# A change to a kernel

A Trainium2 kernel in raw Bass. Each change is traced through the code before it is run; then its result is given, and at the end why.

## The inputs

From the reference program:

~~~python
kernel_name = 'mk_sandwich_d2_jaxref_r4_6c1d9b'
~~~

The reference program's inputs, by name, type and shape:

~~~text
L0_attn_x: float32 [4, 1024, 256]
L0_attn_qkv_w: float32 [768, 256]
L0_attn_qkv_b: float32 [768]
L0_attn_out_w: float32 [256, 256]
L0_attn_out_b: float32 [256]
L0_ffn_W1: float32 [1024, 256]
L0_ffn_b1: float32 [1024]
L0_ffn_W2: float32 [256, 1024]
L0_ffn_b2: float32 [256]
L1_attn_Wq: float32 [1024, 256]
L1_attn_Wk: float32 [1024, 256]
L1_attn_Wv: float32 [1024, 256]
L1_attn_Wo: float32 [256, 1024]
L1_attn_Wg: float32 [1024, 256]
L1_attn_Wog: float32 [1024, 256]
L1_attn_Wd: float32 [16, 256]
L1_attn_bd: float32 [16]
L1_attn_norm_w: float32 [1024]
L1_ffn_gate_W: float32 [256, 8]
L1_ffn_W1: float32 [8, 256, 128]
L1_ffn_b1: float32 [8, 128]
L1_ffn_W2: float32 [8, 128, 256]
L1_ffn_b2: float32 [8, 256]
L1_ffn_Ws1: float32 [256, 128]
L1_ffn_bs1: float32 [128]
L1_ffn_Ws2: float32 [128, 256]
L1_ffn_bs2: float32 [256]
L1_ffn_route_scale: float32 []
~~~

## The kernel

This version passes the check below. Parts that the changes do not touch are left out, as marked.

~~~python
from contextlib import ExitStack
import numpy as np
import concourse.bass as bass
from concourse import mybir
F32 = mybir.dt.float32
F32R = mybir.dt.float32r
BF16 = mybir.dt.bfloat16
ALU = mybir.AluOpType
ACT = mybir.ActivationFunctionType
AX = mybir.AxisListType
P = 128
BATCH, SEQ, D = 4, 1024, 256
TOKENS = BATCH * SEQ
ST = 512
NT = ST // P
NST = TOKENS // ST
KD = D // P
LN_EPS = 1e-5
AH, AD = 16, 16
HG = 4
NG = AH // HG
NBG = BATCH * NG
KT = SEQ // P
QH = SEQ // ST
VW = 32
Q_PART = (0, 0, 1)
K_PART = (0, 1, 0)
STACK = len(Q_PART) * AD
ROWS = STACK + 2
HALF_PE = P // 2
FF = 4 * D
FT = FF // P
GH, GD = 16, 64
# ... lines 34 to 37 left out
class Steps:
    def __init__(self, per):
        self.per, self.base, self.k = per, 0, 0
# ... lines 41 to 49 left out
def runs(part):
    found = []
    for block, a in enumerate(part):
        if found and found[-1][1] + found[-1][2] == a:
            found[-1][2] += 1
        else:
            found.append([block, a, 1])
    return found
def over_supertiles(eng, body):
    body(0, 0, False)
    body(1, 1, False)
    with eng.Fori(1, NST // 2 - 1) as k:
# ... lines 62 to 65 left out
def first(i, n):
    return isinstance(i, int) and i < n
def wait_past(eng, sem, value):
    if not isinstance(value, int) or value > 0:
        eng.wait_ge(sem, value)
def tokens(x):
    return x.rearrange("(i n p) c -> i p n c", p=P, n=NT)
def row(x):
    return x.rearrange("(a c) -> a c", a=1).to_broadcast([P, x.shape[0]])
# ... lines 75 to 84 left out
def normalize_with(nc, dve, x, xn, mv, rs, rs_ready, rs_count, xn_ready):
    dve.wait_ge(rs_ready, rs_count)
# ... lines 87 to 89 left out
def normalize_tiles(nc, dve, x, xn, st, mv, rs, stats, s, rs_ready, rs_count, xn_ready):
    tile_stats(nc, dve, x, st, mv, rs, stats, s)
    normalize_with(nc, dve, x, xn, mv, rs, rs_ready, rs_count, xn_ready)
def inverse_root(nc, pool, rs, half, stats, count, rs_ready):
    pool.wait_ge(stats, count)
    nc.gpsimd.tensor_tensor(rs[:, 1, :], rs[:, 0, :], half[:, 0:rs.shape[2]], ALU.pow).then_inc(rs_ready, 1)
# ... lines 96 to 98 left out
def turn(nc, src, ps, ident, k):
    for n in range(NT):
        last = nc.tensor.transpose(ps[:, n * P:(n + 1) * P], src[:, n, k * P:(k + 1) * P], ident[:, :])
    return last
class Place:
    def __init__(self, nc, ctx, name):
        self.nc, self.ctx, self.name, self.taken = nc, ctx, name, []
        ctx.callback(self.clear)
    def clear(self):
        self.nc.clear_and_free_semaphores(self.taken)
        self.nc.all_engine_barrier()
    def sb(self, name, shape, dt=F32):
        return self.ctx.enter_context(self.nc.sbuf_tensor(f"{self.name}_sb_{name}", shape, dt))
    def ps(self, name, shape, dt=F32):
        return self.ctx.enter_context(self.nc.psum_tensor(f"{self.name}_ps_{name}", shape, dt))
    def sem(self, name):
        self.taken.append(self.nc.alloc_semaphore(f"{self.name}_{name}"))
# ... lines 116 to 122 stand in the diff
        whi, wlo = m.sb("whi", [P, KD, 3 * D], F32R), m.sb("wlo", [P, KD, 3 * D], F32R)
        ident = m.sb("ident", [P, P])
        b_in = m.sb("b_in", [P, 2 * KD])
        b_v = m.sb("b_v", [P, D])
        xin = m.sb("xin", [P, 2, NT, D])
        xn = m.sb("xn", [P, NT, D])
        xhi, xlo = m.sb("xhi", [P, 2, KD, ST], F32R), m.sb("xlo", [P, 2, KD, ST], F32R)
        st, mv, rs = m.sb("st", [P, NT, 6]), m.sb("mv", [P, NT, 2]), m.sb("rs", [P, 2, NT])
        half, half_set = m.sb("half", [P, NT]), m.sem("half_set")
        part = m.sb("part", [P, 2, 4, 2, ST], F32R)
        va = m.sb("va", [P, 2, NT, AH, VW])
# ... lines 134 to 136 left out
        ident_in, w_in, b_ready, x_in = m.sem("ident_in"), m.sem("w_in"), m.sem("b_in"), m.sems("x_in", 2)
# ... lines 138 to 140 left out
        rs_ready, va_set = m.sem("rs_ready"), m.sem("va_set")
        qk_done, v_done, v_taken = m.sem("qk_done"), m.sem("v_done"), m.sem("v_taken")
        hi_ready, lo_ready = m.sem("hi_ready"), m.sem("lo_ready")
        part_out, v_out = m.sems("part_out", 2), m.sems("v_out", 2)
        xv = tokens(x)
        PASSES = ((whi, xhi), (whi, xlo), (wlo, xhi))
        block = ctx.enter_context(nc.Block())
        @block.sync
        def _(sp):
            sp.dma_start(xin[:, 0, :, :], xv[0]).then_inc(x_in[0], 16)
            sp.dma_start(ident[:, :], ident_d).then_inc(ident_in, 16)
            for k in range(KD):
                sp.dma_start(w[:, k, :], w_t.rearrange("(k p) o -> p k o", p=P)[:, k, :]).then_inc(w_in, 16)
            sp.dma_start(b_in[:, :], bias_cols[:, 0:2 * KD]).then_inc(b_ready, 16)
# ... lines 155 to 160 stand in the diff
                for mt in range(4):
                    sp.wait_ge(lo_ready, 4 * i + mt + 1)
                    for g in range(2):
                        sp.dma_start(parts[mt // 2, i, 2 * (mt % 2) + g].rearrange("a c t -> c a t"),
                                     part[64 * g:64 * g + 64, u, mt, :, :].bitcast(F32)).then_inc(part_out[u], 16)
                sp.wait_ge(v_taken, 2 * (i + 1))
                for g in range(NG):
                    sp.dma_start(v_aug[i, g], va[:, u, :, HG * g:HG * (g + 1), :].rearrange("p n h c -> p n (h c)")
                                 ).then_inc(v_out[u], 16)
            over_supertiles(sp, body)
            for s in part_out:
                sp.wait_ge(s, 16 * 8 * NST // 2)
            for s in v_out:
                sp.wait_ge(s, 16 * NG * NST // 2)
        @block.vector
        def _(dve):
# ... lines 177 to 182 left out
            def normalize_x(i, u):
                if not first(i, 1):
                    dve.wait_ge(turned, KD * i)
                normalize_with(nc, dve, xin[:, u, :, :], xn, mv, rs, rs_ready, i + 1, xn_ready)
# ... lines 187 to 191 left out
            def low_part(i, u, mt):
                dve.wait_ge(hi_ready, 4 * i + mt + 1)
                nc.vector.scalar_tensor_tensor(part[:, u, mt, 1, :], psQ[:, mt, :], b_in[:, mt:mt + 1],
                                               part[:, u, mt, 0, :], ALU.add, ALU.subtract).then_inc(lo_ready, 1)
            def take_values(i, u, pair):
                dve.wait_ge(v_done, 2 * i + pair + 1)
                if pair == 0 and not first(i, 2):
                    dve.wait_ge(v_out[u], 8 * NG * (i - u))
                ns = slice(2 * pair, 2 * pair + 2)
                nc.vector.tensor_tensor(va[:, u, ns, :, 1:AD + 1],
                                        psV[:, ns, :].rearrange("p n (h d) -> p n h d", d=AD),
                                        b_v[:, :].rearrange("p (n h d) -> p n h d", n=1, d=AD).to_broadcast([P, 2, AH, AD]),
# ... lines 204 to 226 left out
        def _(pe):
            def turn_in(i):
# ... lines 229 to 231 left out
                for k in range(KD):
                    turn(nc, xn, psT[:, k, :], ident, k).then_inc(turned, 1)
            pe.wait_ge(ident_in, 16)
# ... lines 235 to 259 left out
        def _(act):
# ... lines 261 to 268 left out
            def body(i, u, last):
                for mt in range(4):
                    act.wait_ge(qk_done, 4 * i + mt + 1)
                    if mt == 0 and not first(i, 2):
                        act.wait_ge(part_out[u], 64 * (i - u))
                    nc.scalar.activation(part[:, u, mt, 0, :], psQ[:, mt, :], ACT.Identity,
                                         bias=b_in[:, mt:mt + 1]).then_inc(hi_ready, 1)
                if not last:
                    take_turned(i + 1, 1 - u)
            over_supertiles(act, body)
        @block.gpsimd
        def _(pool):
            minus_half(nc, pool, half, half_set)
            for u in range(2):
# ... lines 283 to 300 stand in the diff
        osb, rb, on = m.sb("osb", [P, QH, ST]), m.sb("rb", [P, QH, ST]), m.sb("on", [P, QH, ST])
        den, rden = m.sb("den", [P, QH, HG * NT]), m.sb("rden", [P, QH, HG * NT])
# ... lines 303 to 310 stand in the diff
        rows_ready, zero_set = m.sem("rows_ready"), m.sem("zero_set")
        osb_ready, den_in, rden_ready, rden_out, rb_in, on_ready, on_out = (
            m.sem(s) for s in ("osb_ready", "den_in", "rden_ready", "rden_out", "rb_in", "on_ready", "on_out"))
        TILES = HG * NT
# ... lines 315 to 322 stand in the diff
                body(0, g, False)
            with eng.Fori(1, BATCH - 1) as b:
                for g in range(NG):
                    body(b, g, False)
            for g in range(NG):
                body(BATCH - 1, g, g == NG - 1)
        def after(b, g):
# ... lines 330 to 406 stand in the diff
            def maxima(b, g, qh, tiles):
                u = unit(b, g, qh)
                for t in tiles:
                    r, c = 1 - t % 2, t // 2
                    dve.wait_ge(maxima_done, TILES * u + t + 1)
                    if t == 0 and not (isinstance(u, int) and u < 2):
                        dve.wait_ge(split, 2 * (u - 1))
# ... lines 414 to 423 stand in the diff
                for qh in range(QH):
                    start = isinstance(b, int) and b == 0 and g == 0 and qh == 0
# ... lines 426 to 436 stand in the diff
            reciprocal(2 * NBG - 1, 1)
        @block.tensor
        def _(pe):
            def maxima_half(b, g, qh, t, c):
                u = unit(b, g, qh)
                r, j, n = 1 - t % 2, t // 2 // NT, t // 2 % NT
                rs = slice(HALF_PE * r, HALF_PE * r + STACK)
                if c == 0:
                    wait_past(pe, maxima_taken, TILES * u + t - 1)
                mm = pe.matmul(psM[:, t % 2, c * ST:(c + 1) * ST], q[rs, g, qh, j, n * P:(n + 1) * P],
                               k[rs, g, j, c * ST:(c + 1) * ST], start=True, stop=True)
                if c == QH - 1:
                    mm.then_inc(maxima_done, 1)
            def ring_slot(pos):
                return (pos + 1) % 3
            def scores(b, g, qh, s, i, turning):
                u, pos = unit(b, g, qh), place(s, i, turning)
                r, j = ORDER[i] % 2, ORDER[i] // 2
                rs = slice(HALF_PE * r, HALF_PE * r + ROWS)
                e = HG * (KT * u + s) + i
# ... lines 457 to 459 left out
                    wait_past(pe, ring_taken, e - 1 if turning and s == TURN_AT and i < 2 else e - 2)
                pe.matmul(psS[:, ring_slot(pos), :], k[rs, g, j, s * P:(s + 1) * P], q[rs, g, qh, j, :],
                          start=True, stop=True).then_inc(ring_done, 1)
            def values(b, g, qh, s):
                u = unit(b, g, qh)
                pe.wait_ge(ring_taken, HG * (KT * u + s + 1))
                if s == 0:
# ... lines 467 to 473 stand in the diff
                pe.wait_ge(split, 2 * (u + 1))
                pe.transpose(psS[0:2 * TILES, slot, 0:P], mparts[:, :, :].bitcast(F32).rearrange("p a t -> p (a t)"),
                             ident[:, :]).then_inc(rows_turned, 1)
            pe.wait_ge(first_in[0], FIRST)
            for t in range(TILES):
                for c in range(QH):
                    maxima_half(0, 0, 0, t, c)
            pe.wait_ge(second_in[0], SECOND)
            for t in range(3):
                for c in range(QH):
                    maxima_half(0, 0, 1, t, c)
            pe.wait_ge(ident_in, 16)
            turn_rows(0, 0)
            for t in range(3, AHEAD):
                for c in range(QH):
                    maxima_half(0, 0, 1, t, c)
            def body(b, g, last):
                for qh in range(QH):
                    u = unit(b, g, qh)
                    start = isinstance(b, int) and b == 0 and g == 0 and qh == 0
# ... lines 494 to 501 stand in the diff
                            turn_rows(u + 1, ring_slot(HG * s))
                        if s == KT // 2 and not last:
                            if qh == 0:
                                pe.wait_ge(first_in[nxt2[1]], FIRST * (nxt2[0] + 1))
                            else:
                                pe.wait_ge(second_in[nxt2[1]], SECOND * (nxt2[0] + 1))
                        for i in range(HG):
                            scores(b, g, qh, s, i, not final)
                            t = AHEAD + 2 * s + i // 2
                            if t < TILES:
                                if not final:
# ... lines 513 to 530 stand in the diff
                if not (isinstance(u, int) and u < 2):
                    act.wait_ge(on_ready, u - 1)
                nc.scalar.copy(osb[:, w, :], psO[:, :]).then_inc(osb_ready, 1)
            def exponentials(u, s, i, turning):
# ... lines 535 to 542 stand in the diff
                for qh in range(QH):
                    u = unit(b, g, qh)
                    start = isinstance(b, int) and b == 0 and g == 0 and qh == 0
                    final = last and qh == 1
                    for s in range(KT):
                        if s == TURN_AT and not final:
# ... lines 549 to 563 stand in the diff
            pool.wait_ge(zero_set, 1)
            def split_maxima(b, g, qh):
                u = unit(b, g, qh)
                pool.wait_ge(maxima_taken, TILES * (u + 1))
                wait_past(pool, rows_turned, u)
                nc.gpsimd.tensor_tensor(mparts[:, 0, :], mx[:, qh, :], zero[:, :], ALU.add).then_inc(split, 1)
# ... lines 570 to 576 stand in the diff
            split_maxima(0, 0, 0)
            def body(b, g, last):
                for qh in range(QH):
                    start = isinstance(b, int) and b == 0 and g == 0 and qh == 0
                    if not (last and qh == 1):
                        split_maxima(*unit_after(b, g, qh))
                    if not start:
                        normalize(unit(b, g, qh) - 1, 1 - qh)
            over_pairs(pool, body)
            normalize(2 * NBG - 1, 1)
def phase_project_ffn(nc, x, att_t, wo_t, bo, w1_t, b1_cols, w2_t, b2, ident_d, x_out):
    with ExitStack() as ctx:
        m = Place(nc, ctx, "ffn")
        wo, b_o = m.sb("wo", [P, KD, D]), m.sb("b_o", [P, D])
        w1, w2 = m.sb("w1", [P, KD * FF]), m.sb("w2", [P, FT * D])
        t1, t2 = m.sb("t1", [P, KD, FF], F32R), m.sb("t2", [P, FT, D], F32R)
        wx = m.sb("wx", [P, FF * KD])
        part_sum, total = m.sb("part_sum", [P, 2, 65]), m.sb("total", [P, 2, 2])
        ones, ident = m.sb("ones", [P, P]), m.sb("ident", [P, P])
        b_h, b_y = m.sb("b_h", [P, FT]), m.sb("b_y", [P, D])
        half, half_set = m.sb("half", [P, NT]), m.sem("half_set")
# ... lines 598 to 612 left out
        first_in, const_in, w_in, x_in, a_in = m.sem("first_in"), m.sem("const_in"), m.sems("w_in", 2), m.sem("x_in"), m.sems("a_in", 2)
# ... lines 614 to 623 left out
        xo_ready, x_outd = m.sem("xo_ready"), m.sems("x_out", 2)
# ... lines 625 to 627 left out
        block = ctx.enter_context(nc.Block())
        @block.sync
        def _(sp):
            def attended(i, u):
                for k in range(KD):
                    sp.dma_start(aT[:, u, k, :],
                                 att_t[i, 2 * P * k:2 * P * (k + 1)].rearrange("(h w) t -> h w t", w=VW)[:, 1:AD + 1, :]
                                 ).then_inc(a_in[u], 16)
            attended(0, 0)
            sp.dma_start(ident[:, :], ident_d).then_inc(first_in, 16)
            sp.dma_start(wo[:, :, :], wo_t.rearrange("(k p) o -> p k o", p=P)).then_inc(first_in, 16)
            sp.dma_start(b_o[:, :], row(bo)).then_inc(first_in, 16)
# ... lines 640 to 649 left out
            def body(i, u, last):
                more = not (isinstance(i, int) and i >= NST - 2)
# ... lines 652 to 667 left out
        def _(dve):
# ... lines 669 to 726 left out
            dve.wait_ge(first_in, N_FIRST)
# ... lines 728 to 735 left out
            def take_y(i, pair):
# ... lines 737 to 740 left out
                nc.vector.tensor_tensor(y[:, tiles, :], psY[:, tiles, :],
                                        b_y[:, :].rearrange("p (n c) -> p n c", n=1).to_broadcast([P, 2, D]),
# ... lines 743 to 752 left out
            def body(i, u, last):
# ... lines 754 to 768 left out
                if not (isinstance(i, int) and i >= NST - 2):
# ... lines 770 to 780 left out
        def _(pe):
# ... lines 782 to 790 left out
            def turn_x(i):
# ... lines 792 to 794 left out
                for k in range(KD):
                    turn(nc, xn, psT[:, k, :], ident, k).then_inc(x_turned, 1)
# ... lines 797 to 808 left out
            def y_part(i, u, n, part):
                cols = slice(n * P, (n + 1) * P)
                if part == 0 and n % 2 == 0 and not first(i, 1):
                    pe.wait_ge(y_taken, 2 * (i - 1) + n // 2 + 1)
                for f in range(F2 * part, F2 * (part + 1)):
# ... lines 814 to 817 left out
                if part and n % 2:
                    mm.then_inc(y_done, 1)
            pe.wait_ge(first_in, N_FIRST)
# ... lines 821 to 827 left out
            def body(i, u, last):
                more = not (isinstance(i, int) and i >= NST - 2)
# ... lines 830 to 847 left out
            for n in range(NT):
                for part in range(2):
                    y_part(NST - 1, 1, n, part)
        @block.scalar
        def _(act):
# ... lines 853 to 869 left out
            def body(i, u, last):
                more = not (isinstance(i, int) and i >= NST - 2)
                for f in range(FT):
# ... lines 873 to 875 left out
                    nc.scalar.activation(h[:, f % 4, :], psH[:, f % 2, :], ACT.Gelu, bias=b_h[:, f:f + 1])
                    if f == 0 and not first(i, 2):
                        act.wait_ge(y_done, 2 * (i - 1))
                    nc.scalar.activation(hhi[:, u, f, :], psH[:, f % 2, :], ACT.Gelu,
                                         bias=b_h[:, f:f + 1]).then_inc(hhi_ready, 1)
# ... lines 881 to 885 left out
        def _(pool):
# ... lines 887 to 907 left out
            def body(i, u, last):
# ... lines 909 to 920 left out
                if not (isinstance(i, int) and i >= NST - 2):
# ... lines 922 to 926 left out
def phase_experts(nc, x, gate_w, w1, b1_cols, w2, b2, ws1, bs1_col, ws2, bs2, route_scale, ident_d, x_out):
    BIG = 3.0e38
    with ExitStack() as ctx:
        m = Place(nc, ctx, "moe")
# ... lines 931 to 936 left out
        ident = m.sb("ident", [P, P])
# ... lines 938 to 955 left out
        ident_in, const_in, w_in, x_in = m.sem("ident_in"), m.sem("const_in"), m.sems("w_in", 2), m.sems("x_in", 2)
        w_hi_ready, w_lo_ready = m.sem("w_hi_ready"), m.sem("w_lo_ready")
        stats, rs_ready, xn_ready = m.sem("stats"), m.sem("rs_ready"), m.sem("xn_ready")
# ... lines 959 to 965 left out
        xo_ready, x_outd = m.sem("xo_ready"), m.sems("x_out", 2)
# ... lines 967 to 970 left out
        block = ctx.enter_context(nc.Block())
        @block.sync
        def _(sp):
            sp.dma_start(xin[:, 0, :, :], xv[0]).then_inc(x_in[0], 16)
            sp.dma_start(ident[:, :], ident_d).then_inc(ident_in, 16)
# ... lines 976 to 979 left out
            sp.dma_start(r_scale[:, :], route_scale.to_broadcast([P, 1])).then_inc(const_in, 16)
# ... lines 981 to 987 left out
            def body(i, u, last):
# ... lines 989 to 991 left out
                if not (isinstance(i, int) and i >= NST - 2):
# ... lines 993 to 1001 left out
        def _(dve):
# ... lines 1003 to 1006 left out
            def pre(i, u):
# ... lines 1008 to 1011 left out
                normalize_tiles(nc, dve, xin[:, u, :, :], xn, st, mv, rs, stats, s, rs_ready, i + 1, xn_ready)
                s.end()
            def wide(a):
                return a[:, :].rearrange("p (n e) -> p n e", e=1).to_broadcast([P, NT, NE])
# ... lines 1016 to 1120 left out
        def _(pe):
            def turn_in(i, k):
# ... lines 1123 to 1129 left out
                turn(nc, xn, psX[k], ident, k).then_inc(turned, 1)
# ... lines 1131 to 1163 left out
            pe.wait_ge(ident_in, 16)
# ... lines 1165 to 1199 left out
        def _(act):
# ... lines 1201 to 1222 left out
            def body(i, u, last):
# ... lines 1224 to 1228 left out
                for e in range(E):
# ... lines 1230 to 1235 left out
                    nc.scalar.activation(hhi[:, u, e, :], psH[:, (e + u) % 2, :], ACT.Gelu,
                                         bias=b_h[:, e:e + 1]).then_inc(h_ready, 1)
# ... lines 1238 to 1281 left out
NC = NT
# ... lines 1283 to 1290 left out
def phase_gla(nc, x, wq_t, wk_t, wv_t, wg_t, wog_t, wo_t, wd_t, bd, norm_cols, ident_d, const, decay_rows, decay_exp,
              x_out):
    with ExitStack() as ctx:
# ... lines 1294 to 1297 left out
        ident, up_to, after = m.sb("ident", [P, P]), m.sb("up_to", [P, P]), m.sb("after", [P, P])
# ... lines 1299 to 1310 left out
        rows = m.sb("rows", [32 + GH, NC, P])
# ... lines 1312 to 1326 left out
        ident_in, const_in, w_in, x_in = m.sem("ident_in"), m.sem("const_in"), m.sem("w_in"), m.sems("x_in", 2)
        stage_in, w_hi_ready, w_lo_ready, xlo_ready = m.sems("stage_in", 2), m.sem("w_hi_ready"), m.sem("w_lo_ready"), m.sem("xlo_ready")
        const_set, wo_scaled, wd_hi_ready, wd_ready = m.sem("const_set"), m.sem("wo_scaled"), m.sem("wd_hi"), m.sem("wd_ready")
        stats, rs_ready, xn_ready, turned, xT_ready = (m.sem(s) for s in ("stats", "rs_ready", "xn_ready", "turned", "xT_ready"))
# ... lines 1331 to 1334 left out
        dm_in, eg_in = m.sems("dm_in", 2), m.sems("eg_in", 2)
# ... lines 1336 to 1356 left out
        def _(sp):
            sp.dma_start(xin[:, 0, :, :], xv[0]).then_inc(x_in[0], 16)
            sp.dma_start(ident[:, :], ident_d).then_inc(ident_in, 16)
# ... lines 1360 to 1374 left out
            def rows_to_dram(i, u):
                sp.wait_ge(g_row_ready, i + 1)
                sp.dma_start(decay_rows[u].rearrange("n h t -> h n t"), rows[0:GH, :, :]).then_inc(rows_out, 16)
                sp.wait_ge(e_row_ready, i + 1)
                for odd in range(2):
                    sp.dma_start(decay_exp[u, :, odd].rearrange("n j t -> j n t"),
                                 rows[32 + odd:32 + GH:2, :, :]).then_inc(rows_out, 16)
                sp.wait_ge(rows_out, ROWS_OUT * (i + 1))
            def load_decays(i, u, n):
# ... lines 1384 to 1390 left out
                for odd in range(2):
                    r = decay_exp[u, n, odd].rearrange("j t -> (j t)")
                    sp.dma_start(eg[GD * odd:GD * (odd + 1), n % 2, :, :].rearrange("p j t -> p (j t)"),
                                 r.rearrange("(a c) -> a c", a=1).to_broadcast([GD, J * P])).then_inc(eg_in[n % 2], 16)
# ... lines 1395 to 1415 left out
        def _(pe):
            def turn_in(i, k):
# ... lines 1418 to 1422 left out
                turn(nc, xn, psX_flat, ident, k).then_inc(turned, 1)
# ... lines 1424 to 1448 left out
            def values(i, u, n, h):
                c = NC * i + n
                pe.wait_ge(sig_ready if h == 0 else kg_ready, 2 * c + 2)
                project(h, wv, h, u, n, v_done)
# ... lines 1453 to 1459 left out
            def decay_inputs(i, u):
                pe.wait_ge(xlo_ready, KD * (i + 1))
                for n in range(NC):
                    for k in range(KD):
                        for p, (part, xp) in enumerate(PASSES):
                            mm = pe.matmul(psX[:, 0, n * GH:(n + 1) * GH], xp[:, u, k, n * P:(n + 1) * P],
                                           wd_parts[:, part, k, :], start=(k == 0 and p == 0),
# ... lines 1467 to 1483 left out
            def keys_turned(i, n, g):
# ... lines 1485 to 1493 left out
                for jj in range(4):
                    j = 4 * g + jj
                    mm = pe.transpose(psX[:, jj, :], kg[:, n % 2, j * P:(j + 1) * P], ident[:, :])
                mm.then_inc(kt_done, 1)
            def half_supertile(i, u, hf, c, turning):
                base = J * i + PAIRS * hf
                def pair(jp, w, done):
                    cols = slice(hf * HALF, (hf + 1) * HALF)
                    for j in (2 * jp, 2 * jp + 1):
                        for k in range(KD):
                            for p, (part, xp) in enumerate(PASSES):
                                mm = pe.matmul(psP[:, jp % 2, (j % 2) * HALF:(j % 2 + 1) * HALF],
                                               w[:, part, k, j * P:(j + 1) * P], xp[:, u, k, cols],
# ... lines 1507 to 1514 left out
                if c is not None:
# ... lines 1516 to 1524 left out
            def slot(i, u, n, last):
                c = NC * i + n
                ahead = not (last and n == NC - 1)
                nxt = after_slot(i, u, n)
# ... lines 1529 to 1576 left out
                if ahead:
                    gate(*nxt, 0)
# ... lines 1579 to 1583 left out
                if ahead:
                    key(*nxt, 0)
# ... lines 1586 to 1589 left out
                if ahead:
                    gate(*nxt, 1)
# ... lines 1592 to 1594 left out
                if ahead:
                    key(*nxt, 1)
                    keys_turned(nxt[0], nxt[2], 0)
                from_chunk(1)
                if ahead:
                    values(*nxt, 0)
                    keys_turned(nxt[0], nxt[2], 1)
                    values(*nxt, 1)
                if n % 2 and ahead:
                    half_supertile(nxt[0], nxt[1], nxt[2] // 2, c, n == 1 and not last)
            pe.wait_ge(ident_in, 16)
# ... lines 1606 to 1620 left out
            values(0, 0, 0, 0)
            keys_turned(0, 0, 0)
            values(0, 0, 0, 1)
# ... lines 1624 to 1634 left out
        def _(act):
# ... lines 1636 to 1652 left out
            def decay_exps(i, u, n, g):
# ... lines 1654 to 1656 left out
                for h in range(8 * g, 8 * g + 8):
                    done = nc.scalar.activation(dm[:, n % 2, h, :], dm[:, n % 2, h, :], ACT.Exp,
                                                bias=neg_g[:, u, n, h:h + 1])
                done.then_inc(dm_ready, 1)
            def softplus(i):
                act.wait_ge(z_ready, 2 * i + 2)
                nc.scalar.activation(zabs[:, :, :], zabs[:, :, :], ACT.Exp, scale=-1.0).then_inc(soft, 1)
                act.wait_ge(soft, 2 * i + 1)
                nc.scalar.activation(zabs[:, :, :], zabs[:, :, :], ACT.Ln, bias=1.0).then_inc(soft, 1)
            def take_columns(i, u):
# ... lines 1667 to 1670 left out
                nc.scalar.activation(to_end[:, u, :, :].rearrange("p n h -> p (n h)"), psX[:, 0, NC * GH:2 * NC * GH],
                                     ACT.Exp, scale=-1.0).then_inc(to_end_ready, 1)
            def take_rows(i):
# ... lines 1674 to 1676 left out
                nc.scalar.activation(rows[32:32 + GH, :, :], psX[0:GH, :, :], ACT.Exp, scale=-1.0).then_inc(e_row_ready, 1)
# ... lines 1678 to 1750 left out
        def _(dve):
# ... lines 1752 to 1757 left out
            def normalize_x(i, u):
                if not first(i, 1):
                    dve.wait_ge(turned, KD * i)
                normalize_with(nc, dve, xin[:, u, :, :], xn, mv, rs, rs_ready, i + 1, xn_ready)
# ... lines 1762 to 1788 left out
            def decay_logits(i):
                dve.wait_ge(z_done, i + 1)
                nc.vector.tensor_tensor(z[:, :, :], psX[:, 0, 0:NC * GH].rearrange("p (n h) -> p n h", h=GH),
                                        b_d[:, :].rearrange("p (n h) -> p n h", n=1).to_broadcast([P, NC, GH]),
# ... lines 1793 to 1808 left out
            def take_rows(i):
                dve.wait_ge(rows_done, i + 1)
                wait_past(dve, rows_out, 0 if first(i, 1) else ROWS_OUT * i)
                nc.vector.tensor_scalar(rows[0:GH, :, :], psX[0:GH, :, :], -1.0, None, ALU.mult).then_inc(g_row_ready, 1)
# ... lines 1813 to 1928 left out
        def _(pool):
# ... lines 1930 to 1935 left out
            def mask(i, n, g):
# ... lines 1937 to 1939 left out
                nc.gpsimd.tensor_tensor(dm[:, n % 2, hs, :], dm[:, n % 2, hs, :],
                                        masked[:, :].rearrange("p (h t) -> p h t", h=1).to_broadcast([P, 8, P]),
                                        ALU.add).then_inc(masked_ready, 1)
            def weigh_keys(i, u, n):
# ... lines 1944 to 1946 left out
                nc.gpsimd.tensor_tensor(kg[:, n % 2, :].rearrange("p (h d) -> p h d", d=GD),
                                        kg[:, n % 2, :].rearrange("p (h d) -> p h d", d=GD),
                                        to_end[:, u, n, :].rearrange("p (h d) -> p h d", d=1).to_broadcast([P, GH, GD]),
# ... lines 1950 to 1953 left out
            def slot(i, u, n, last):
# ... lines 1955 to 1962 left out
                nc.gpsimd.tensor_tensor(state[:, :, :], state[:, :, :], eg[:, n % 2, :, P - 1:P].to_broadcast([P, J, P]),
# ... lines 1964 to 1968 left out
                if n == 1 and not last:
                    inverse_root(nc, pool, rs, half, stats, LN * (i + 2), rs_ready)
# ... lines 1971 to 1980 left out
            inverse_root(nc, pool, rs, half, stats, LN, rs_ready)
# ... lines 1982 to 1984 left out
            nc.gpsimd.tensor_tensor(wo[:, :, :], wo[:, :, :],
                                    norm_w[:, :].rearrange("p (j c) -> p j c", c=1).to_broadcast([P, J, D]),
# ... lines 1987 to 1999 left out
def sandwich(nc, x, qkv_w_t, qkv_b, qkv_b_cols, out_w_t, out_b, ffn_w1_t, ffn_b1_cols, ffn_w2_t, ffn_b2,
             wq_t, wk_t, wv_t, wo_t, wg_t, wog_t, wd_t, bd, norm_cols,
             gate_w, moe_w1, moe_b1_cols, moe_w2, moe_b2, ws1, bs1_col, ws2, bs2, route_scale,
             ident, up_to, after, masked, out):
    def scratch(name, shape, dt=F32):
        return nc.dram_tensor(name, shape, dt, kind="Internal").ap()
    parts = scratch("qk_parts", [2, NST, NG, 2, HG * AD, ST])
    v_aug = scratch("values", [NST, NG, P, NT, HG * VW])
    dens, att_t = scratch("sums", [QH, HG * ST]), scratch("attended", [NST, NG * P, ST])
# ... lines 2009 to 2016 stand in the diff
    phase_experts(nc, x3, gate_w, moe_w1, moe_b1_cols, moe_w2, moe_b2, ws1, bs1_col, ws2, bs2, route_scale,
                  ident, out)
def kernel(**inputs):
    import concourse.bacc as bacc
    from concourse.bass_utils import run_bass_kernel_spmd
    a = {name: np.asarray(v) for name, v in inputs.items()}
    l0a, l0f, l1a, l1f = "L0_attn_", "L0_ffn_", "L1_attn_", "L1_ffn_"
    def columns(v):
        return v.reshape(-1, P).T
    def heads_in_turn(v):
        qk = v[:2 * D].reshape(2, NG, HG, AD, *v.shape[1:]).swapaxes(2, 3).reshape(2 * D, *v.shape[1:])
        return np.concatenate([qk, v[2 * D:]])
    laid_out = {
        "x": a[l0a + "x"].reshape(TOKENS, D),
        "qkv_w_t": heads_in_turn(a[l0a + "qkv_w"]).T,
        "qkv_b": a[l0a + "qkv_b"],
        "qkv_b_cols": columns(heads_in_turn(a[l0a + "qkv_b"])),
# ... lines 2034 to 2052 left out
        "ident": np.eye(P, dtype=np.float32),
# ... lines 2054 to 2064 left out
    return r.results[0]["out"].reshape(BATCH, SEQ, D)
~~~

## The check

Each version is built for the chip and then run in the instruction-level simulator with its race detector on. The run must end, and the outputs must be finite and agree with the reference within bounds. A version can fail by a data race, a semaphore race, a deadlock, NaN or inf, wrong values, a read of memory that it has not written, or a refusal by the build. The simulator fills memory that was never written with NaN and refuses most reads of bytes that still belong to an earlier tile. The race detector takes semaphore waits and drains, with what follows from them, as order. Queue order serves between TensorE's matmuls and transposes, except in the row-tile case below; on another engine it does not order a compute instruction's write after an earlier compute instruction's read, whatever the distance. It also counts as data races, when nothing orders them, two engines on one PSUM bank and 32-partition quadrant, reads included; two matmuls from different row tiles of one tiling mode into one bank and quadrant; and two Pool instructions in which different Q7 cores both read or both write the same 16 partitions, the cores being counted from each operand's start partition. A wait on an engine's compute instruction covers its earlier compute instructions. Most reads of SBUF or PSUM bytes last written under another tensor's name are refused, padding included.

## Change 1, to the kernel above

~~~diff
--- before.py
+++ after.py
@@ -116,7 +116,7 @@
         return self.taken[-1]
     def sems(self, name, n):
         return [self.sem(f"{name}{k}") for k in range(n)]
-def phase_qkv(nc, x, w_t, bias, bias_cols, ident_d, parts, v_aug):
+def phase_qkv(nc, x, w_t, bias, bias_cols, ident_d, parts, v_aug, stacks):
     with ExitStack() as ctx:
         m = Place(nc, ctx, "qkv")
         w = m.sb("w", [P, KD, 3 * D])
@@ -155,6 +155,12 @@
             sp.dma_start(b_v[:, :], row(bias[2 * D:3 * D])).then_inc(b_ready, 16)
             sp.dma_start(xin[:, 1, :, :], xv[1]).then_inc(x_in[1], 16)
             def body(i, u, last):
+                if isinstance(i, int) and i == NST - 2:
+                    for o in range(2):
+                        sp.wait_ge(part_out[o], 16 * 8)
+                        sp.wait_ge(v_out[o], 16 * NG)
+                    stacks.load_first(sp, 0, 0, True)
+                    stacks.load_second(sp, 0, 0)
                 if not (isinstance(i, int) and i >= NST - 2):
                     sp.wait_ge(xn_ready, NT * (i + 1))
                     sp.dma_start(xin[:, u, :, :], xv[i + 2]).then_inc(x_in[u], 16)
@@ -283,18 +289,53 @@
                 nc.gpsimd.memset(va[:, u, :, :, 0:1], 1.0).then_inc(va_set, 1)
                 nc.gpsimd.memset(va[:, u, :, :, AD + 1:VW], 0.0).then_inc(va_set, 1)
             inverse_root(nc, pool, rs, half, ln_step, LN, rs_ready)
+            pool.wait_ge(rs_ready, 1)
+            stacks.minus(nc.gpsimd, 0)
+            pool.wait_ge(stacks.minus_set[0], 2)
             def body(i, u, last):
                 if not last:
                     inverse_root(nc, pool, rs, half, ln_step, LN * (i + 2), rs_ready)
             over_supertiles(pool, body)
-def phase_attention(nc, parts, v_aug, ident_d, dens, att_t):
+class Stacks:
+    def __init__(self, m, parts, v_aug):
+        self.parts = parts.rearrange("t (b s) g a c x -> t b s g a c x", s=QH)
+        self.v_aug = v_aug.rearrange("(b s) g p n c -> b s g p n c", s=QH)
+        self.q = m.sb("q", [P, NG, QH, 2, ST], F32R)
+        self.k = m.sb("k", [P, NG, 2, SEQ], F32R)
+        self.v = m.sb("v", [P, NG, KT, HG * VW])
+        self.minus_set, self.first_in, self.second_in = m.sems("minus_set", NG), m.sems("first_in", NG), m.sems("second_in", NG)
+    FIRST = 16 * 2 * (len(runs(Q_PART)) + len(runs(K_PART)))
+    SECOND = 16 * (2 * len(runs(Q_PART)) + 1)
+    def minus(self, eng, g):
+        for r in range(2):
+            eng.memset(self.k[HALF_PE * r + 32:HALF_PE * (r + 1), g, :, :].bitcast(F32), -1.0).then_inc(self.minus_set[g], 1)
+    def load_queries(self, sp, b, qh, g, sem):
+        for blk, a, n in runs(Q_PART):
+            for r in range(2):
+                sp.dma_start(self.q[HALF_PE * r + AD * blk:HALF_PE * r + AD * (blk + n), g, qh, :, :].bitcast(F32),
+                             self.parts[0, b, qh, g, a:a + n].rearrange("a (c j r) t -> r (a c) j t", r=2, j=2)[r]
+                             ).then_inc(sem, 16)
+    def load_first(self, sp, b, g, fresh):
+        self.load_queries(sp, b, 0, g, self.first_in[g])
+        for blk, a, n in runs(K_PART):
+            if fresh and AD * (blk + n) > 32:
+                sp.wait_ge(self.minus_set[g], 2)
+            for r in range(2):
+                sp.dma_start(self.k[HALF_PE * r + AD * blk:HALF_PE * r + AD * (blk + n), g, :, :].bitcast(F32)
+                             .rearrange("p j (s t) -> p j s t", s=QH),
+                             self.parts[1, b, :, g, a:a + n].rearrange("s a (c j r) t -> r (a c) j s t", r=2, j=2)[r]
+                             ).then_inc(self.first_in[g], 16)
+    def load_second(self, sp, b, g):
+        self.load_queries(sp, b, 1, g, self.second_in[g])
+        sp.dma_start(self.v[:, g, :, :].rearrange("p (s n) c -> p s n c", s=QH),
+                     self.v_aug[b, :, g].rearrange("s p n c -> p s n c")).then_inc(self.second_in[g], 16)
+def phase_attention(nc, stacks, ident_d, dens, att_t):
     with ExitStack() as ctx:
         m = Place(nc, ctx, "att")
-        q = m.sb("q", [P, NG, QH, 2, ST], F32R)
-        k = m.sb("k", [P, NG, 2, SEQ], F32R)
-        v = m.sb("v", [P, NG, KT, HG * VW])
+        LAG = 2
+        q, k, v = stacks.q, stacks.k, stacks.v
         ident = m.sb("ident", [P, P])
-        pt = m.sb("pt", [P, 2, HG, ST])
+        pt = m.sb("pt", [P, LAG + 2, HG, ST])
         mx, zero = m.sb("mx", [P, QH, HG * NT]), m.sb("zero", [P, HG * NT])
         mparts = m.sb("mparts", [P, 2, HG * NT], F32R)
         mrow = m.sb("mrow", [2 * HG * NT, P], F32R)
@@ -303,8 +344,9 @@
         psM = m.ps("psM", [P, 2, SEQ])
         psS = m.ps("psS", [P, 3, ST])
         psO = m.ps("psO", [P, ST])
-        ident_in, minus_set = m.sem("ident_in"), m.sems("minus_set", NG)
-        first_in, second_in = m.sems("first_in", NG), m.sems("second_in", NG)
+        ident_in = m.sem("ident_in")
+        first_in, second_in, minus_set = stacks.first_in, stacks.second_in, stacks.minus_set
+        FIRST, SECOND = stacks.FIRST, stacks.SECOND
         maxima_done, maxima_taken = m.sem("maxima_done"), m.sem("maxima_taken")
         ring_done, ring_taken, pv_done = m.sem("ring_done"), m.sem("ring_taken"), m.sem("pv_done")
         split, rows_turned, rows_in = m.sem("split"), m.sem("rows_turned"), m.sem("rows_in")
@@ -315,8 +357,6 @@
         AHEAD = TILES // 2
         TURN_AT = 5
         ORDER = (0, 2, 1, 3)
-        FIRST = 16 * 2 * (len(runs(Q_PART)) + QH * len(runs(K_PART)))
-        SECOND = 16 * (2 * len(runs(Q_PART)) + QH)
         block = ctx.enter_context(nc.Block())
         def over_pairs(eng, body):
             for g in range(NG):
@@ -330,77 +370,61 @@
             return (b, g + 1) if g < NG - 1 else (b + 1, 0)
         def unit_after(b, g, qh):
             return (b, g, 1) if qh == 0 else (*after(b, g), 0)
+        def unit_before(b, g, qh):
+            return (b, g, 0) if qh else ((b, g - 1, 1) if g else (b - 1, NG - 1, 1))
         def unit(b, g, qh):
             return 2 * (NG * b + g) + qh
         def place(s, i, turning):
             return HG * s + i + (1 if turning and s >= TURN_AT else 0)
         @block.sync
         def _(sp):
-            def stack(t, dst, b, s, g, part, sem, minus=None):
-                for blk, a, n in runs(part):
-                    if minus is not None and AD * (blk + n) > 32:
-                        sp.wait_ge(minus, 2)
-                    for r in range(2):
-                        sp.dma_start(dst[HALF_PE * r + AD * blk:HALF_PE * r + AD * (blk + n)].bitcast(F32),
-                                     parts[t, 2 * b + s, g, a:a + n].rearrange("a (c j r) t -> r (a c) j t", r=2, j=2)[r]
-                                     ).then_inc(sem, 16)
-            def load_first(b, g, minus=None):
-                stack(0, q[:, g, 0, :, :], b, 0, g, Q_PART, first_in[g])
-                for s in range(QH):
-                    stack(1, k[:, g, :, s * ST:(s + 1) * ST], b, s, g, K_PART, first_in[g], minus)
-            def load_second(b, g):
-                stack(0, q[:, g, 1, :, :], b, 1, g, Q_PART, second_in[g])
-                for s in range(QH):
-                    sp.dma_start(v[:, g, s * NT:(s + 1) * NT, :], v_aug[2 * b + s, g]).then_inc(second_in[g], 16)
             def rows(b, g, qh, finished=None):
                 u = unit(b, g, qh)
                 sp.wait_ge(rows_ready, u + 1)
                 for a in range(2):
-                    for r in range(2):
-                        p = HALF_PE * r + STACK + a
-                        if a and r and finished is not None:
-                            sp.wait_ge(on_ready, finished + 1)
-                        sp.dma_start(q[p:p + 1, g, qh, :, :].bitcast(F32).rearrange("p j t -> p (j t)"),
-                                     mrow[TILES * a + 8 * r:TILES * a + 8 * r + 8, :].bitcast(F32)).then_inc(rows_in, 16)
+                    if a and finished is not None:
+                        sp.wait_ge(on_ready, finished + 1)
+                    sp.dma_start(q[STACK + a:P:HALF_PE, g, qh, :, :].bitcast(F32).rearrange("p j t -> p (j t)"),
+                                 mrow[TILES * a:TILES * (a + 1), :].bitcast(F32)).then_inc(rows_in, 16)
             def sums(u, w):
                 sp.wait_ge(osb_ready, u + 1)
-                for j in range(HG):
-                    sp.dma_start(den[VW * j:VW * (j + 1), w, :], osb[VW * j:VW * j + 1, w, :]).then_inc(den_in, 16)
+                sp.dma_start(den[:, w, :], osb[0:P:VW, w, :]).then_inc(den_in, 16)
                 sp.wait_ge(rden_ready, u + 1)
                 sp.dma_start(dens[w].rearrange("(p c) -> p c", p=P), rden[:, w, :]).then_inc(rden_out, 16)
                 sp.wait_ge(rden_out, 16 * (u + 1))
-                for j in range(HG):
-                    sp.dma_start(rb[VW * j:VW * (j + 1), w, :],
-                                 dens[w, j * ST:(j + 1) * ST].rearrange("(a c) -> a c", a=1).to_broadcast([VW, ST])
-                                 ).then_inc(rb_in, 16)
+                sp.dma_start(rb[:, w, :], dens[w].rearrange("(j a c) -> j a c", j=HG, a=1).to_broadcast([HG, VW, ST])
+                             ).then_inc(rb_in, 16)
             def out(b, g, qh):
                 sp.dma_start(att_t[2 * b + qh, P * g:P * (g + 1)], on[:, qh, :]).then_inc(on_out, 16)
-            for g in range(NG - 1):
-                load_first(0, g, minus_set[g])
-                if g == 0:
-                    sp.dma_start(ident[:, :], ident_d).then_inc(ident_in, 16)
-                load_second(0, g)
+            sp.dma_start(ident[:, :], ident_d).then_inc(ident_in, 16)
+            for g in range(1, NG - 1):
+                stacks.load_first(sp, 0, g, True)
+                stacks.load_second(sp, 0, g)
             rows(0, 0, 0)
             def body(b, g, last):
                 for qh in range(QH):
-                    start = isinstance(b, int) and b == 0 and g == 0 and qh == 0
-                    pb, pg, pq = (b, g, 0) if qh else ((b, g - 1, 1) if g else (b - 1, NG - 1, 1))
+                    u = unit(b, g, qh)
+                    start = first(u, 1)
+                    pb, pg, pq = unit_before(b, g, qh)
+                    ppb, ppg, ppq = unit_before(pb, pg, pq)
                     if not start:
-                        sums(unit(pb, pg, pq), pq)
+                        sums(u - 1, pq)
+                    if not (last and qh == 1):
+                        rows(*unit_after(b, g, qh), None if first(u, 2) else u - 2)
+                    else:
+                        sp.wait_ge(on_ready, u - 1)
+                    if not first(u, 2):
+                        out(ppb, ppg, ppq)
                     nb, ng = (b, NG - 1) if g == 0 else (b + 1, g - 1)
                     if qh == 0 and not (isinstance(nb, int) and nb >= BATCH):
-                        load_first(nb, ng, minus_set[ng] if start else None)
-                        load_second(nb, ng)
-                    if not (last and qh == 1):
-                        rows(*unit_after(b, g, qh), None if start else unit(pb, pg, pq))
-                    else:
-                        sp.wait_ge(on_ready, unit(pb, pg, pq) + 1)
-                    if not start:
-                        out(pb, pg, pq)
+                        stacks.load_first(sp, nb, ng, start)
+                        stacks.load_second(sp, nb, ng)
             over_pairs(sp, body)
-            sums(2 * NBG - 1, 1)
-            sp.wait_ge(on_ready, 2 * NBG)
-            out(BATCH - 1, NG - 1, 1)
+            for qh in range(QH):
+                if qh:
+                    sums(2 * NBG - 1, 1)
+                sp.wait_ge(on_ready, 2 * NBG - 1 + qh)
+                out(BATCH - 1, NG - 1, qh)
             sp.wait_ge(on_out, 16 * 2 * NBG)
         @block.vector
         def _(dve):
@@ -414,10 +438,8 @@
                     nc.vector.tensor_reduce(mx[:, qh, 8 * r + c:8 * r + c + 1], psM[:, t % 2, :], AX.X,
                                             ALU.max).then_inc(maxima_taken, 1)
             def reciprocal(u, w):
-                dve.wait_ge(den_in, 64 * (u + 1))
+                dve.wait_ge(den_in, 16 * (u + 1))
                 nc.vector.reciprocal(rden[:, w, :], den[:, w, :]).then_inc(rden_ready, 1)
-            for r in range(2):
-                nc.vector.memset(k[HALF_PE * r + 32:HALF_PE * (r + 1), 0, :, :].bitcast(F32), -1.0).then_inc(minus_set[0], 1)
             maxima(0, 0, 0, range(TILES))
             maxima(0, 0, 1, range(AHEAD))
             def body(b, g, last):
@@ -426,11 +448,9 @@
                     nxt = unit_after(b, g, qh)
                     nxt2 = unit_after(*nxt)
                     if not (last and qh == 1):
-                        maxima(*nxt, range(AHEAD, AHEAD + 5))
+                        maxima(*nxt, range(AHEAD, TILES))
                     if not start:
                         reciprocal(unit(b, g, qh) - 1, 1 - qh)
-                    if not (last and qh == 1):
-                        maxima(*nxt, range(AHEAD + 5, TILES))
                     if not last:
                         maxima(*nxt2, range(AHEAD))
             over_pairs(dve, body)
@@ -467,7 +487,7 @@
                     wait_past(pe, osb_ready, u)
                 for j in range(HG):
                     mm = pe.matmul(psO[VW * j:VW * (j + 1), :], v[:, g, s, VW * j:VW * (j + 1)],
-                                   pt[:, s % 2, j, :], start=(s == 0), stop=(s == KT - 1),
+                                   pt[:, s % (LAG + 2), j, :], start=(s == 0), stop=(s == KT - 1),
                                    tile_position=(0, VW * j))
                 mm.then_inc(pv_done, 1)
             def turn_rows(u, slot):
@@ -494,8 +514,8 @@
                     final = last and qh == 1
                     nxt = unit_after(b, g, qh)
                     nxt2 = unit_after(*nxt)
-                    pb, pg, pq = (b, g, 0) if qh else ((b, g - 1, 1) if g else (b - 1, NG - 1, 1))
-                    pe.wait_ge(rows_in, 64 * (u + 1))
+                    pb, pg, pq = unit_before(b, g, qh)
+                    pe.wait_ge(rows_in, 32 * (u + 1))
                     for s in range(KT):
                         if s == TURN_AT and not final:
                             pe.wait_ge(ring_taken, HG * (KT * u + s) - 2)
@@ -513,18 +533,19 @@
                                     maxima_half(*nxt, t, i % 2)
                             elif not last:
                                 maxima_half(*nxt2, t - TILES, i % 2)
-                            if i == 2:
-                                if s:
-                                    values(b, g, qh, s - 1)
+                            if i == 1:
+                                if s >= LAG:
+                                    values(b, g, qh, s - LAG)
                                 elif not start:
-                                    values(pb, pg, pq, KT - 1)
+                                    values(pb, pg, pq, KT - LAG + s)
             over_pairs(pe, body)
-            values(BATCH - 1, NG - 1, 1, KT - 1)
+            for s in range(KT - LAG, KT):
+                values(BATCH - 1, NG - 1, 1, s)
         @block.scalar
         def _(act):
             def copy_rows(u, slot):
                 act.wait_ge(rows_turned, u + 1)
-                wait_past(act, rows_in, 64 * u)
+                wait_past(act, rows_in, 32 * u)
                 nc.scalar.copy(mrow[:, :], psS[0:2 * TILES, slot, 0:P]).then_inc(rows_ready, 1)
             def copy_outputs(u, w):
                 act.wait_ge(pv_done, KT * (u + 1))
@@ -535,8 +556,8 @@
                 pos = place(s, i, turning)
                 act.wait_ge(ring_done, HG * (KT * u + s) + i + 1)
                 if i == 0:
-                    wait_past(act, pv_done, KT * u + s - 1)
-                nc.scalar.activation(pt[:, s % 2, ORDER[i], :], psS[:, (pos + 1) % 3, :], ACT.Exp,
+                    wait_past(act, pv_done, KT * u + s - LAG - 1)
+                nc.scalar.activation(pt[:, s % (LAG + 2), ORDER[i], :], psS[:, (pos + 1) % 3, :], ACT.Exp,
                                      scale=AD ** -0.5).then_inc(ring_taken, 1)
             copy_rows(0, 0)
             def body(b, g, last):
@@ -549,15 +570,14 @@
                             copy_rows(u + 1, (HG * s + 1) % 3)
                         for i in range(HG):
                             exponentials(u, s, i, not final)
-                            if s == 0 and i == 2 and not start:
+                            if s == LAG - 1 and i == HG - 1 and not start:
                                 copy_outputs(u - 1, 1 - qh)
             over_pairs(act, body)
             copy_outputs(2 * NBG - 1, 1)
         @block.gpsimd
         def _(pool):
             for g in range(1, NG):
-                for r in range(2):
-                    nc.gpsimd.memset(k[HALF_PE * r + 32:HALF_PE * (r + 1), g, :, :].bitcast(F32), -1.0).then_inc(minus_set[g], 1)
+                stacks.minus(nc.gpsimd, g)
             for g in range(1, NG):
                 pool.wait_ge(minus_set[g], 2)
             nc.gpsimd.memset(zero[:, :], 0.0).then_inc(zero_set, 1)
@@ -570,7 +590,7 @@
                 pool.wait_ge(split, 2 * u + 1)
                 nc.gpsimd.tensor_tensor(mparts[:, 1, :], mx[:, qh, :], mparts[:, 0, :], ALU.subtract).then_inc(split, 1)
             def normalize(u, w):
-                pool.wait_ge(rb_in, 64 * (u + 1))
+                pool.wait_ge(rb_in, 16 * (u + 1))
                 if not (isinstance(u, int) and u < 2):
                     pool.wait_ge(on_out, 16 * (u - 1))
                 nc.gpsimd.tensor_tensor(on[:, w, :], osb[:, w, :], rb[:, w, :], ALU.mult).then_inc(on_ready, 1)
@@ -2009,8 +2029,10 @@
     x2, x3 = (scratch(f"stream{k}", [TOKENS, D]) for k in (2, 3))
     decay_rows, decay_exp = scratch("decay_rows", [2, NC, GH, P]), scratch("decay_exp", [2, NC, 2, J, P])
     const = {"up_to": up_to, "after": after, "masked": masked}
-    phase_qkv(nc, x, qkv_w_t, qkv_b, qkv_b_cols, ident, parts, v_aug)
-    phase_attention(nc, parts, v_aug, ident, dens, att_t)
+    with ExitStack() as ctx:
+        stacks = Stacks(Place(nc, ctx, "stack"), parts, v_aug)
+        phase_qkv(nc, x, qkv_w_t, qkv_b, qkv_b_cols, ident, parts, v_aug, stacks)
+        phase_attention(nc, stacks, ident, dens, att_t)
     phase_project_ffn(nc, x, att_t, out_w_t, out_b, ffn_w1_t, ffn_b1_cols, ffn_w2_t, ffn_b2, ident, x2)
     phase_gla(nc, x2, wq_t, wk_t, wv_t, wg_t, wog_t, wo_t, wd_t, bd, norm_cols, ident, const,
               decay_rows, decay_exp, x3)
~~~

### Trace

1. Diff in order.
- `phase_qkv` takes `stacks`. SP, at i = NST-2 = 6, waits on `part_out`/`v_out` and loads pair (0,0).
- Pool in qkv writes the -1 rows of k for g = 0.
- `Stacks` now owns q, k, v and 12 semaphores. `FIRST`/`SECOND` change.
- Attention: `LAG = 2`, and `pt` grows from 2 to 4 slots.
- SP: `rows` goes from 4 DMAs to 2, `den` from 4 to 1, `rb` from 4 to 1. `out` lags by two units, and loads move after `rows`.
- DVE: one memset pair is removed and `reciprocal` moves after all of `nxt`.
- PE: `values` lags two steps, at `i == 1`.
- ACT: pt slots, `pv_done` and `rows_in` counts change; `copy_outputs` goes to s = 1, i = 3.
- Pool: `minus` is called through `stacks`, and the `rb_in` count changes.

2. Space. q is 4·2·2·512·4 = 32 KiB, k 32 KiB, v 16 KiB. Beside them the qkv tensors printed come to about 96 KiB, so roughly 176 KiB. The Trainium skill gives about 208 KiB usable. Attention itself adds 16 KiB for `pt`. No shortage appears.

3. Does the early load read DRAM before it is stored? Batch 0 is supertiles 0 and 1. Each posts 4·2 DMAs on `part_out[u]` = 128 and 4 on `v_out[u]` = 64, which are the waits `16 * 8` and `16 * NG`. Could supertile 2's increments fill the 128? ACT waits `part_out[u], 64 * (i - u)` = 128 before it writes `part` for i = 2, and SP's later stores wait on what follows. For `v_out`, DVE waits `8 * NG * (i - u)` = 64. Only the intended increments can meet the waits. The later stores of 6 and 7 touch other DRAM rows.

4. Pool in qkv. The new memsets start at partitions 32 and 96, so cores counted from the start differ from those of the full-height `va` memsets. `pool.wait_ge(rs_ready, 1)` waits on the inverse root, and with it the earlier Pool work. `pool.wait_ge(stacks.minus_set[0], 2)` closes the other side. The two memsets write disjoint partitions.

5. Counts and shapes. `runs(Q_PART)` = [0,0,1],[1,0,2]; `runs(K_PART)` = [0,0,2],[2,0,1]. `load_first` issues 4 + 4 DMAs = 128 = FIRST; `load_second` 4 + 1 = 80 = SECOND. K run 2 covers rows 32 to 47 and 96 to 111, and it waits `minus_set[g], 2`. Run 1 stays on rows 0 to 31 and 64 to 95. The k destination [16n,2,2,512] matches the source (a c) j s t, where a's stride of 64·512 is 16 times c's 4·512. The v load is p s n c on both sides.

6. Merged DMAs. `q[STACK + a:P:HALF_PE]` names partitions 48+a and 112+a with 1024 elements each, and `mrow` gives 16 rows of 128: rows 0-7 go to r = 0 and 8-15 to r = 1, as before. `den[:, w, :]` is 128·16 elements from `osb[0:P:VW]`, 4·512: partition 32j+q takes osb[32j, 16q..], the old mapping. `rb` takes j, copy, c in order: partition 32j+a gets sums of head j. Partitions step in dim 0 only, and the GLA phase already stores with a partition step of 2. The counts 32, 16 and 16 match the new waits on PE, ACT, DVE and Pool.

7. pt ring. Exp at (u,s) waits `pv_done` ≥ 8u+s-3, meaning that value steps through index 8u+s-4 are done, the previous user of slot s % 4. KT = 8 divides by 4, so slots line up across units. u = 0, s = 3 needs no wait; s = 4 waits for 1. PE runs values(s-2) at step s, so values(s-4) was issued two steps before. At u ≥ 1, s = 0 and 1 run steps 6 and 7 of u-1. The tail issues 6 and 7 of unit 31.

8. psO. ACT copies u-1 after exp (1,3), once `pv_done` ≥ 8u; PE issued values(u-1,7) at s = 1, i = 1, before scores (1,3). values(u,0) at s = 2 waits `osb_ready` ≥ u. No bank overlap and no circle: ACT needs nothing of PE past step 1 for that copy.

9. Do loads overwrite operands still in use, now that values lag? At unit u = 2·pair SP loads slot g-1, whose v is read by values(u-1,6) and (u-1,7) during unit u. Before the loads stands `sums(u - 1, pq)`, beginning with `osb_ready` ≥ u, which follows `pv_done` ≥ 8u. That covers PE's earlier reads of q and k too. At u = 0 the slot is g = 3, not yet used, with `fresh` true.

10. SP buffers with the longer lag. sums(u) at unit u+1 rewrites `rb[w]` and `dens[w]`, last read for u-2. In unit u, `rows(u+1)` waited `on_ready` ≥ u-1, so normalize(u-2) finished, which itself waited for `rb_in`. At u = 2 the wait is 1, ahead of sums(2) in unit 3. The last unit waits `on_ready` ≥ 30 before sums(31). `den` and `rden` are held by the `rden_ready` and `rden_out` waits. `osb` is held by `on_ready` in `copy_outputs`.

11. `on` and `out`. Units 2 to 31 send 0 to 29; the tail sends 30 and 31 after `on_ready` 31 and 32, 32 in all. normalize(u) waits `on_out` ≥ 16(u-1), outs 0 to u-2, for its slot. Can out(u-1) be in flight there beside out(u-2)? Hardly: SP posts each on one queue, and the `rden_out` wait of `sums(u)` stands between them, except for out(29) and out(30). In the prior version sums(u-1) stood between the pair, and out(u-1) even preceded sums(u); the `on_out` wait keeps its count and its issue order, although the Trainium skill warns that two DMAs on one semaphore can mix. The residue is a small doubt about out(29) and out(30), which have no `sums` between them.

12. Deadlock over the new order. In unit u, DVE takes maxima u+1 tiles 8-15 (PE steps 0-3), then reciprocal(u-1), which needs sums(u-1), which needs ACT's step 1. Pool's split(u+1) needs those maxima and comes before normalize(u-1). PE's turn at step 5 needs the split. `rows(u+1)` then needs `rows_ready` u+2 and normalize(u-2), which Pool does in unit u-1 using rb of sums(u-2) and out(u-4), both already issued. Loads after `rows` are needed only two pairs later. No cycle.

13. Weighing: the riskiest new access is the refill of v under the lagged values, closed by `sp.wait_ge(osb_ready, u + 1)` inside `sums`. The early DRAM read is closed by the four qkv waits. Leftover doubt lies in the builder's view of the merged DMA shapes and in the shared `on_out`. The forecast is a pass.

Verdict before the run: it passes the check (chance of passing: 83 in 100).

### Result

The version failed with a semaphore race.

~~~text
SemaphoreRace: SP (I-1306) increments semaphore 127:att_rb_in from 16 to 32 and is not ordered after Pool (I-10670)'s wait for it >= 16, which can be met by SP (I-1297) (incremented it to 16) and also by this update: on hardware the wait may pass after either.
~~~

## Trying a fix

SP (I-1306) is the `rb` DMA of `sums(1, 1)`, and SP (I-1297) that of `sums(0, 0)`; Pool (I-10670) is `normalize(0, 0)` waiting for 16. Formerly `rows` in unit u waited `on_ready` for u, so normalize(u-1) preceded sums(u). The change makes that u-1 and drops it for u < 2. The second DMA is ordered after neither the wait nor the first DMA's increment. `on_out` has the same slip: out(u-1) now follows sums(u), with only normalize(u-1) known finished. A repair must keep neighbouring units' increments apart. One semaphore per slot does so and keeps the lag: on slot w, counts are 8(u-w)+16 for `rb_in` and 8(u-w) for `on_out`.

~~~diff
--- before.py
+++ after.py
@@ -352,6 +352,7 @@
         split, rows_turned, rows_in = m.sem("split"), m.sem("rows_turned"), m.sem("rows_in")
         rows_ready, zero_set = m.sem("rows_ready"), m.sem("zero_set")
-        osb_ready, den_in, rden_ready, rden_out, rb_in, on_ready, on_out = (
-            m.sem(s) for s in ("osb_ready", "den_in", "rden_ready", "rden_out", "rb_in", "on_ready", "on_out"))
+        osb_ready, den_in, rden_ready, rden_out, on_ready = (
+            m.sem(s) for s in ("osb_ready", "den_in", "rden_ready", "rden_out", "on_ready"))
+        rb_in, on_out = m.sems("rb_in", 2), m.sems("on_out", 2)
         TILES = HG * NT
         AHEAD = TILES // 2
@@ -394,7 +395,7 @@
                 sp.wait_ge(rden_out, 16 * (u + 1))
                 sp.dma_start(rb[:, w, :], dens[w].rearrange("(j a c) -> j a c", j=HG, a=1).to_broadcast([HG, VW, ST])
-                             ).then_inc(rb_in, 16)
+                             ).then_inc(rb_in[w], 16)
             def out(b, g, qh):
-                sp.dma_start(att_t[2 * b + qh, P * g:P * (g + 1)], on[:, qh, :]).then_inc(on_out, 16)
+                sp.dma_start(att_t[2 * b + qh, P * g:P * (g + 1)], on[:, qh, :]).then_inc(on_out[qh], 16)
             sp.dma_start(ident[:, :], ident_d).then_inc(ident_in, 16)
             for g in range(1, NG - 1):
@@ -426,5 +427,6 @@
                 sp.wait_ge(on_ready, 2 * NBG - 1 + qh)
                 out(BATCH - 1, NG - 1, qh)
-            sp.wait_ge(on_out, 16 * 2 * NBG)
+            for s in on_out:
+                sp.wait_ge(s, 16 * NBG)
         @block.vector
         def _(dve):
@@ -591,7 +593,7 @@
                 nc.gpsimd.tensor_tensor(mparts[:, 1, :], mx[:, qh, :], mparts[:, 0, :], ALU.subtract).then_inc(split, 1)
             def normalize(u, w):
-                pool.wait_ge(rb_in, 16 * (u + 1))
+                pool.wait_ge(rb_in[w], 8 * (u - w) + 16)
                 if not (isinstance(u, int) and u < 2):
-                    pool.wait_ge(on_out, 16 * (u - 1))
+                    pool.wait_ge(on_out[w], 8 * (u - w))
                 nc.gpsimd.tensor_tensor(on[:, w, :], osb[:, w, :], rb[:, w, :], ALU.mult).then_inc(on_ready, 1)
             split_maxima(0, 0, 0)
~~~

On one slot, sums(u) follows `on_ready` ≥ u-1, hence the wait in normalize(u-2); out(u) follows normalize(u), hence its wait for out(u-2). Both increments are then ordered after the earlier waits. Each slot gets 16 outputs, matching the final 16 * NBG. Two more semaphores are taken and no memory. The risks are a symbolic count in the loop and a further fault in the reordered loads or lagged values that this one hid. Chance of passing: 84 in 100.

The patched version passed the check.

The run confirms that with `rb_in` and `on_out` counted per slot the check passes; nothing was run on a chip. The patch cures the `rb_in` fault without a new wait and gives up none of the lag, only two more semaphores. The `on_out` half was not tested alone. In the tries, "out(u-1) now follows sums(u)" fails for u = 31: the tail issues out(30) before `sums(31)`. The try's "`on_out` has the same slip" is also wrong. Before the change out(u-1) was likewise issued with only normalize(u-1) known finished, and not after normalize(u)'s wait.

## Why change 1 failed

The deciding rule, which the message applies, is that a further increment must be ordered after the wait, or after the increments which that wait counted. Before the change `None if start else unit(pb, pg, pq)` gave the first of these.

The Trainium skill's DMA page says two in-flight DMAs on one semaphore can fill each other's count. The loads here are about a unit apart.

The trace in hindsight. Step 10 went wrong. It tested `rb` only as a buffer: "`rows(u+1)` waited `on_ready` ≥ u-1, so normalize(u-2) finished". That protects slot reuse two units apart, while the shared counter needed the `rb` DMA of sums(u) to come after normalize(u-1)'s wait, or after the increment of the `rb` DMA of sums(u-1). Step 6 checked only the new count of 16. Putting `None if first(u, 2) else u - 2` beside the removed `None if start else unit(pb, pg, pq)` shows the guard slipping by one unit.

Step 11 met the same kind of question on `on_out`. One queue orders no completions across the engines over which a DMA may be spread. In both versions out(u-1) is not ordered after normalize(u)'s wait for 16(u-1). No message names it, and the prior version passed the check with it. The patched version removes the doubt with `on_out[w]`, whose next increment, out(u), follows normalize(u) through `on_ready`.

To carry over. When a change lets a DMA run one more unit ahead of its consumer, check each shared completion semaphore as well as the double-buffered data: the next increment must be ordered after the wait for the previous count or after the increments which that wait counted. One semaphore per slot meets this where the slot's next DMA is already ordered after the wait for its previous one.
